# A change to a kernel

A Trainium2 kernel in raw Bass. Each change is traced through the code before it is run; then its result is given, and at the end why.

## The inputs

From the reference program:

~~~python
kernel_name = 'mk_vit_tower_postln_d1_tok_img768_r4_9e1d5a'
~~~

The reference program's inputs, by name, type and shape:

~~~text
x: float32 [16, 3, 64, 64]
L0_tok_W0: float32 [64, 48]
L0_tok_b0: float32 [64]
L0_tok_W1: float32 [64, 192]
L0_tok_b1: float32 [64]
L0_tok_W2: float32 [64, 768]
L0_tok_b2: float32 [64]
L0_tok_Wf: float32 [192, 192]
L0_tok_bf: float32 [192]
L0_tok_idx0: int32 [4096]
L0_tok_idx1: int32 [1024]
L0_tok_idx2: int32 [256]
L0_attn_Wq: float32 [192, 192]
L0_attn_Wk: float32 [192, 192]
L0_attn_Wv: float32 [192, 192]
L0_attn_Wo: float32 [192, 192]
L0_attn_Wg: float32 [192, 192]
L0_attn_lr_weight: float32 [12, 1, 192]
L0_attn_lr_bias: float32 [12, 1]
L0_attn_learnable_token_idx: float32 [16]
L0_attn_norm_weight: float32 [12, 16]
L0_attn_norm_bias: float32 [12, 16]
L0_attn_post_norm_weight: float32 [192]
L0_attn_post_norm_bias: float32 [192]
L0_attn_W1: float32 [12, 16, 64]
L0_attn_b1: float32 [12, 1, 64]
L0_attn_W2: float32 [12, 64, 16]
L0_attn_b2: float32 [12, 1, 16]
L0_ffn_w1: float32 [192, 96]
L0_ffn_b1: float32 [96]
L0_ffn_w2: float32 [96, 8]
L0_ffn_b2: float32 [8]
L0_ffn_down_w: float32 [8, 192, 256]
L0_ffn_down_b: float32 [8, 256]
L0_ffn_up_w: float32 [8, 256, 192]
L0_ffn_gamma: float32 [192]
L0_ffn_beta: float32 [192]
~~~

## The kernel

This version passes the check below. Parts that the changes do not touch are left out, as marked.

~~~python
import numpy as np
import concourse.bass as bass
from concourse import mybir
from contextlib import ExitStack
F32 = mybir.dt.float32
U32 = mybir.dt.uint32
ALU = mybir.AluOpType
ACT = mybir.ActivationFunctionType
AX = mybir.AxisListType.X
P = 128
B, T, W = 16, 256, 192
NH, D, F = 12, 16, 64
# ... lines 13 to 34 left out
def rsqrt(nc, step, own, y, a, x, var, eps, tag, scale=1.0):
    V = nc.vector
# ... lines 37 to 66 left out
def tokenizer(nc, A, hT, LR, ident):
# ... lines 68 to 81 left out
    with ExitStack() as ctx:
# ... lines 83 to 120 left out
        with nc.Block() as block:
# ... lines 122 to 237 left out
                    q = nc.tensor.transpose(pb[:, u * NH:(u + 1) * NH], LE[:, u * P:(u + 1) * P], ident[0:NH, 0:NH])
                q.then_inc(filled, 1)
            @block.scalar
            def _(act):
                def job(k, out, in_, func=ACT.Copy, **kw):
                    act.wait_ge(filled, k + 1)
                    nc.scalar.activation(out, in_, func, **kw).then_inc(act_emptied, 1)
                for k in range(4):
                    job(J_T1 + k, X1T[:, k // 2, (k % 2) * BANK:(k % 2 + 1) * BANK], bank[(J_T1 + k) % NBANK][0:K1, :])
                for k in range(4):
                    job(J_T2 + k, X2T[:, 2 * k:2 * k + 2, :].rearrange("p j n -> p (j n)"),
                        bank[(J_T2 + k) % NBANK][0:K2, :])
                x0 = X0T[:].rearrange("p (b t n) -> p b t n", b=B, t=2)
                for k in range(8):
                    job(J_T0 + k, x0[:, 4 * (k // 2):4 * (k // 2) + 4, k % 2, :],
                        bank[(J_T0 + k) % NBANK][0:K0, :].rearrange("p (b n) -> p b n", b=4))
                act.wait_ge(weights_loaded, 16 * 13)
                for k in range(8):
                    job(J_Y0 + k, YA[0:EMB, k * BANK:(k + 1) * BANK], bank[(J_Y0 + k) % NBANK][0:EMB, :],
                        ACT.Identity, bias=bias01[0:EMB, 0:1])
                for i in range(NS // 2):
                    if i >= 2:
                        act.wait_ge(h_stored[i % 2], 32 * (i // 2))
                    k = J_H + 3 * i
                    job(k, HA[:, i % 2, :], bank[k % NBANK][:, :])
                    job(k + 2, LE[:, i * BANK:(i + 1) * BANK], bank[(k + 2) % NBANK][0:NH, :], ACT.Exp, scale=-1.0)
            @block.vector
            def _(dve):
                dve.wait_ge(weights_loaded, 16 * 13)
                for k in range(2):
                    dve.wait_ge(filled, J_Y1 + k + 1)
                    nc.vector.tensor_scalar(Y1[EMB:P, 8 * k:8 * k + 8, 1:T1 + 1],
                                            bank[(J_Y1 + k) % NBANK][EMB:P, :].rearrange("p (b t) -> p b t", b=8),
                                            bias01[EMB:P, 0:1], None, ALU.add).then_inc(dve_emptied, 1)
                dve.wait_ge(filled, J_Y2 + 1)
                nc.vector.tensor_scalar(Y2[:, :, 1:T2 + 1],
                                        bank[J_Y2 % NBANK][0:EMB, 0:B * T2].rearrange("p (b t) -> p b t", b=B),
                                        bias2[:, 0:1], None, ALU.add).then_inc(dve_emptied, 1)
                for Y, rows, t in ((Y1, slice(EMB, P), T1), (Y2, slice(0, EMB), T2)):
                    if t == T1:
                        dve.wait_ge(dve_emptied, 3)
                    nc.vector.tensor_copy(Y[rows, :, 0:1], Y[rows, :, 1:2]).then_inc(padded, 1)
                    nc.vector.tensor_copy(Y[rows, :, t + 1:t + 2], Y[rows, :, t:t + 1]).then_inc(padded, 1)
                dve.wait_ge(padded, 4)
                nc.vector.tensor_tensor(D1[EMB:P], Y1[EMB:P, :, 1:T1 + 2], Y1[EMB:P, :, 0:T1 + 1],
                                        ALU.subtract).then_inc(padded, 1)
                nc.vector.tensor_tensor(D2[:], Y2[:, :, 1:T2 + 2], Y2[:, :, 0:T2 + 1], ALU.subtract).then_inc(padded, 1)
                dve.wait_ge(padded, 6)
                for Y, Df, rows, t, out in ((Y1, D1, slice(EMB, P), T1, YA), (Y2, D2, slice(0, EMB), T2, YB)):
                    R = T // t
                    o = out[rows, :].rearrange("p (b k r) -> p b k r", b=B, r=R)
                    for r in range(R):
                        w = (r + 0.5) / R - 0.5
                        first = 0 if w < 0 else 1
                        w = w + 1.0 if w < 0 else w
                        q = nc.vector.scalar_tensor_tensor(o[:, :, :, r], Df[rows, :, first:first + t], w,
                                                           Y[rows, :, first:first + t], ALU.mult, ALU.add)
                    q.then_inc(levels_done, 1)
                for i in range(NS // 2):
                    k = J_H + 3 * i + 1
                    if i >= 2:
                        dve.wait_ge(h_stored[i % 2], 32 * (i // 2))
                    dve.wait_ge(filled, k + 1)
                    nc.vector.tensor_copy(HB[0:WB, i % 2, :], bank[k % NBANK][0:WB, :]).then_inc(dve_emptied, 1)
                dve.wait_ge(filled, J_LR + 1)
                nc.vector.tensor_scalar(LR[:], bank[J_LR % NBANK][:, 0:NU * NH], float(D), float(D),
                                        ALU.mult, ALU.add).then_inc(lr_steps, 1)
                dve.wait_ge(lr_steps, 1)
                nc.vector.reciprocal(LR[:], LR[:]).then_inc(lr_steps, 1)
                dve.wait_ge(lr_steps, 2)
SPARE = 3
JOBS = [("attn", 4, "dve"), ("z2", 4, "dve"), ("kqT", 6, "act"), ("z2b", 4, "act"), ("w2", 2, "dve"), ("m1", 3, "dve"),
        ("w2T", 2, "act"), ("gT", 3, "act"), ("proj", 2, "act"), ("gx", 2, "dve"), ("z1", 2, "dve"),
        ("z1b", 2, "dve"), ("w1", 2, "dve"), ("xT", 2, "act"), ("xbT", 2, "act"), ("b1", 2, "dve")]
SLOTS = [f"{n}{i}" for n, k, _ in JOBS for i in range(k)]
READER = {f"{n}{i}": r for n, k, r in JOBS for i in range(k)}
NJ = len(SLOTS)
PADDED = SLOTS + [None] * (-NJ % 4)
NP = len(PADDED)
SLOT_OF = {s: i for i, s in enumerate(PADDED) if s}
# ... lines 318 to 327 stand in the diff
def count_of(engine, job):
    if engine == "act":
        return ACT_STEPS.index(job) + 1
    return DVE_STEPS.index(DVE_OF.get(job, job)) + 1
def scan(nc, A, hT, attn, q_dram, LR, ident):
    with ExitStack() as ctx:
        sb = lambda name, shape: ctx.enter_context(nc.sbuf_tensor(name, shape, F32))
        two = lambda name, shape: [sb(f"{name}_{i}", shape) for i in range(2)]
        sem = lambda name: ctx.enter_context(nc.semaphore(name))
        HD, HF, HP = NH * D, NH * F, NH * P
        block_mask = sb("block_mask", [P, P])
        neg_tril = sb("neg_tril", [P, P])
        neg_last = sb("neg_last", [P, P])
        tok = sb("tok", [P, MB])
        half_last = sb("half_last", [P, 2])
        recip = sb("recip", [P, MB])
        lnw, lnb, lnw2 = sb("lnw", [P, HD]), sb("lnb", [P, HD]), sb("lnw2", [P, HD])
        WqkvA, WqkvB = sb("WqkvA", [P, 3 * W]), sb("WqkvB", [WB, 3 * W])
        w2_small = sb("w2_small", [P, NH // 2, D])
        W1s = two("W1s", [P, HF])
        b1s = two("b1s", [P, HF])
        W2s = two("W2s", [P, HP // 2])
        W2T = two("W2T", [P, HF])
        b2s = two("b2s", [P, HD])
        hA, hB = two("hA", [P, P]), two("hB", [WB, P])
        QKV = sb("QKV", [P, 3 * W])
        K_bd, Q_bd = two("K_bd", [P, HP]), sb("Q_bd", [P, HP])
        KT, QT = sb("KT", [P, HP]), two("QT", [P, HP])
        M1T, M2T = two("M1T", [P, HP]), sb("M2T", [P, HP])
        target, tt = two("target", [P, HD]), sb("tt", [P, HD])
        x, x_sq, arg, th = sb("x", [P, HF]), sb("x_sq", [P, HF]), sb("arg", [P, HF]), sb("th", [P, HF])
        tmp, dg = sb("tmp", [P, HF]), sb("dg", [P, HF])
        X2 = two("X2", [P, HF])
        X2T, XbT = two("X2Tr", [P, HF]), sb("XbT", [P, HF])
        xb, X2b = sb("xb", [P, HF]), sb("X2b", [P, HF])
        Zm, Zb, b2_copy = sb("Zm", [P, HP]), sb("Zb", [P, HP]), sb("b2_copy", [P, HD])
        z, zc, zs, xh, g = sb("z", [P, HD]), sb("zc", [P, HD]), sb("zs", [P, HD]), sb("xh", [P, HD]), sb("g", [P, HD])
        st = sb("st", [P, 8, NH])
        G2, G2bd, GT = two("G2v", [P, HD]), two("G2bd", [P, HP]), sb("GT", [P, HP])
        G1 = sb("G1v", [P, HF])
        out = two("scan_out", [P, HD])
        bank = [ctx.enter_context(nc.psum_tensor(f"scan_bank{i}", [P, BANK], F32)) for i in range(NBANK)]
        consts_loaded, consts_made, state_made = sem("consts_loaded"), sem("consts_made"), sem("state_made")
        pe_filled, act_done, dve_done, pool_done = sem("pe_filled"), sem("act_done"), sem("dve_done"), sem("pool_done")
        h_loaded = [sem("h_loaded0"), sem("h_loaded1")]
        out_stored = [sem("out_stored0"), sem("out_stored1")]
        q_stored, first_projected, first_copied = sem("q_stored"), sem("first_projected"), sem("first_copied")
        done = {"act": act_done, "dve": dve_done}
        per = {"act": len(ACT_STEPS), "dve": len(DVE_STEPS), "pool": len(POOL_STEPS), "pe": NJ}
        class Step:
            def __init__(self, i, c):
                self.i, self.c = i, c
                self.n, self.u, self.p = c % 2, (c - 1) % 2, c % 2
            def at(self, each, k, back=0):
                const = each * (self.c - back) + k
                return const if isinstance(self.i, int) else self.i * (2 * each) + const
        def bank_of(s, job):
            return bank[(s.c * NP + SLOT_OF[job]) % NBANK]
        def act_at(s, name, back=0):
            return s.at(per["act"], ACT_STEPS.index(name) + 1, back)
        def dve_at(s, name, back=0):
            return s.at(per["dve"], DVE_STEPS.index(name) + 1, back)
        def pool_at(s, name, back=0):
            return s.at(per["pool"], POOL_STEPS.index(name) + 1, back)
        def pe_at(s, job, back=0):
            return s.at(NJ, SLOTS.index(job) + 1, back)
        def steps(eng, first, body, last, sign_off=None):
            first(Step(0, 0))
            with eng.Fori(0, NU // 2) as i:
                body(Step(i, 1))
                body(Step(i, 2))
            last(Step(0, NU + 1))
        head = lambda ap, h, n: ap[:, h * n:(h + 1) * n]
        SPLIT = [(0, 2, 4, 6), (1, 3, 5, 7), (8, 10), (9, 11)]
        PLACE = {h: n for n, h in enumerate(h for hs in SPLIT for h in hs)}
        rows_of = lambda h: slice(F * (h % 2), F * (h % 2) + F)
        heads4 = lambda ap: ap.rearrange("p (h n) -> p h n", n=P)
        def split_view(ap, k):
            part = ap[:, 0:8 * P] if k < 2 else ap[:, 8 * P:]
            return part.rearrange("p (h two n) -> p two h n", two=2, n=P)[:, k % 2]
# ... lines 408 to 411 left out
        with nc.Block() as block:
# ... lines 413 to 463 left out
            def _(pe):
# ... lines 465 to 512 left out
                def xT(s):
                    pe.wait_ge(dve_done, dve_at(s, "x2"))
                    transposes(s, "xT", 0, X2[s.n], range(4))
                    transposes(s, "xT", 1, X2[s.n], range(4, 6))
# ... lines 517 to 525 left out
                def attn2(s):
# ... lines 527 to 529 left out
                def z2b(s):
                    pe.wait_ge(dve_done, dve_at(s, "attn3"))
# ... lines 532 to 536 left out
                def w2(s):
                    for k, qs in enumerate((range(4), range(4, 6))):
                        pb = free(s, f"w2{k}")
                        for m, q2 in enumerate(qs):
                            for par in range(2):
                                h = 2 * q2 + par
                                q = nc.tensor.matmul(pb[rows_of(par), m * P:(m + 1) * P], head(X2[s.p], h, F),
# ... lines 544 to 547 left out
                def skip(s, a, b=None):
                    pe.wait_ge(pe_filled, s.at(NJ, SLOTS.index(a)))
                    pe.sem_inc(pe_filled, (SLOTS.index(b) if b else NJ) - SLOTS.index(a))
                def first(s):
                    skip(s, "attn0", "kqT0")
                    kq(s)
                    skip(s, "z2b0", "m10")
                    m1(s)
                    w2T(s)
                    skip(s, "gT0", "proj0")
                    proj(s)
                    skip(s, "gx0", "z10")
                    z1(s)
                    skip(s, "z1b0", "xT0")
                    xT(s)
                    xbT(s)
                    skip(s, "b10")
                def body(s):
                    attn2(s)
# ... lines 567 to 581 left out
                    pe.wait_ge(dve_done, dve_at(s, "gx1"))
# ... lines 583 to 594 left out
                def last(s):
                    attn2(s)
                    skip(s, "z20", "z2b0")
# ... lines 598 to 607 left out
            def _(act):
                def skip(s, a, b=None):
                    act.wait_ge(act_done, s.at(per["act"], ACT_STEPS.index(a)))
                    act.sem_inc(act_done, (ACT_STEPS.index(b) if b else len(ACT_STEPS)) - ACT_STEPS.index(a))
# ... lines 612 to 627 left out
                def first_layer(s):
                    proj(s)
                    act.wait_ge(dve_done, dve_at(s, "z11"))
                    nc.scalar.activation(x_sq[:], x[:], ACT.Square).then_inc(act_done, 1)
                    act.wait_ge(dve_done, dve_at(s, "arg"))
                    nc.scalar.activation(th[:], arg[:], ACT.Tanh, scale=GELU_C).then_inc(act_done, 1)
# ... lines 634 to 640 left out
                def first(s):
                    kq(s)
                    skip(s, "z2b0", "w2T0")
                    wide(s, "w2T", W2T[s.p])
                    skip(s, "gT0", "proj0")
                    first_layer(s)
                    skip(s, "gelu_b", "xT0")
# ... lines 648 to 660 left out
                def last(s):
                    skip(s, "kqT0", "z2b0")
# ... lines 663 to 670 left out
            def _(pool):
                TT = nc.gpsimd.tensor_tensor
                def skip(s, a, b=None):
                    pool.wait_ge(pool_done, s.at(per["pool"], POOL_STEPS.index(a)))
                    pool.sem_inc(pool_done, (POOL_STEPS.index(b) if b else len(POOL_STEPS)) - POOL_STEPS.index(a))
                def step(ins):
                    ins.then_inc(pool_done, 1)
                def masked(dst, src):
                    step(TT(dst[:].rearrange("p (h b d) -> p h b d", h=NH, b=BH),
                            bcast(src.rearrange("p (h d) -> p h d", h=NH), 2, BH),
                            bcast(block_mask[:].rearrange("p (b d) -> p b d", b=BH), 1, NH), ALU.mult))
                def inputs(s):
                    Q, K, V = (QKV[:, k * W:(k + 1) * W] for k in range(3))
                    masked(K_bd[s.n], K)
                    masked(Q_bd, Q)
                    step(TT(tt[:], K, V, ALU.subtract))
                    pool.wait_ge(pool_done, pool_at(s, "t0"))
                    step(TT(tt[:], tt[:], lnb[:], ALU.add))
                    pool.wait_ge(pool_done, pool_at(s, "t1"))
                    step(TT(target[s.n][:], tt[:], lnw[:], ALU.mult))
                def output(s):
                    pool.wait_ge(act_done, act_at(s, "z2b3"))
                    step(TT(Zb[:].rearrange("p (h n) -> p h n", n=P), Zb[:].rearrange("p (h n) -> p h n", n=P),
                            bcast(block_mask[:, :], 1, NH), ALU.mult))
                    by_image = Zb[:].rearrange("p (h b d) -> p h b d", h=NH, b=BH)
                    n = BH
                    for name in ("zb_mask", "zb_half", "zb_quarter"):
                        pool.wait_ge(pool_done, pool_at(s, name))
                        n //= 2
                        if n > 1:
                            step(TT(by_image[:, :, 0:n], by_image[:, :, 0:n], by_image[:, :, n:2 * n], ALU.add))
                        else:
                            step(TT(out[s.p][:].rearrange("p (h d) -> p h d", h=NH), by_image[:, :, 0], by_image[:, :, 1],
                                    ALU.add))
                    pool.wait_ge(pool_done, pool_at(s, "zb_fold"))
                    step(TT(out[s.p][:], out[s.p][:], b2_copy[:], ALU.add))
                def first(s):
                    pool.wait_ge(first_copied, 3)
                    inputs(s)
                    skip(s, "b2_copy")
                def body(s):
                    pool.wait_ge(act_done, act_at(s, "proj1", 1))
                    pool.wait_ge(pe_filled, pe_at(s, "w11", 1))
                    inputs(s)
                    step(nc.gpsimd.tensor_copy(b2_copy[:], b2s[s.p][:]))
                    pool.wait_ge(out_stored[s.p], s.i * 16 + 16)
                    output(s)
                def last(s):
                    skip(s, "k_bd", "b2_copy")
                    step(nc.gpsimd.tensor_copy(b2_copy[:], b2s[s.p][:]))
                    pool.wait_ge(out_stored[s.p], 16 * (NU // 2 + 1))
                    output(s)
                pool.wait_ge(consts_loaded, 16 * (14 + 2 * BH))
                steps(pool, first, body, last)
            @block.vector
            def _(dve):
                def skip(s, a, b=None):
                    dve.wait_ge(dve_done, s.at(per["dve"], DVE_STEPS.index(a)))
                    dve.sem_inc(dve_done, (DVE_STEPS.index(b) if b else len(DVE_STEPS)) - DVE_STEPS.index(a))
                def own(s, name):
                    dve.wait_ge(dve_done, dve_at(s, name))
                def step(ins):
                    ins.then_inc(dve_done, 1)
                V = nc.vector
                by_head = lambda ap: ap.rearrange("p (h d) -> p h d", h=NH)
                stat = lambda k: bcast(st[:, k, :], 2, D)
                def halves(s, job, emit):
                    for k, c in enumerate((slice(0, BANK), slice(BANK, HF))):
                        dve.wait_ge(pe_filled, pe_at(s, f"{job}{k}"))
                        step(emit(c, bank_of(s, f"{job}{k}")[:, 0:c.stop - c.start]))
                def attention(s, banks):
                    for k in banks:
                        dve.wait_ge(pe_filled, pe_at(s, f"attn{k}"))
                        n0 = PLACE[SPLIT[k][0]] * P
                        step(V.scalar_tensor_tensor(heads4(M2T[:, n0:n0 + len(SPLIT[k]) * P]),
                                                    split_bank(bank_of(s, f"attn{k}"), k), 1.0,
                                                    split_mask(neg_tril, k), ALU.add, ALU.mult))
                def diagonal(s, job, fold, dst, b2):
                    for k in range(4):
                        dve.wait_ge(pe_filled, pe_at(s, f"{job}{k}"))
                        step(V.tensor_tensor(split_view(Zm[:], k), split_bank(bank_of(s, f"{job}{k}"), k),
                                             split_mask(block_mask, k), ALU.mult))
                    own(s, f"{job}3")
                    step(V.tensor_reduce(z[:], Zm[:].rearrange("p (h b d) -> p h d b", h=NH, b=BH), AX, ALU.add))
                    own(s, fold)
                    step(V.tensor_tensor(dst, z[:], b2[:], ALU.add))
# ... lines 757 to 763 stand in the diff
                    skip(s, "w10")
                def m1(s):
                    for k in range(3):
                        dve.wait_ge(pe_filled, pe_at(s, f"m1{k}"))
                        step(V.scalar_tensor_tensor(heads4(M1T[s.n][:, k * BANK:(k + 1) * BANK]),
                                                    heads4(bank_of(s, f"m1{k}")[:, :]), 1.0,
                                                    bcast(neg_tril[:, :], 1, 4), ALU.add, ALU.mult))
                def first_layer(s):
                    halves(s, "z1", lambda c, pb: V.tensor_tensor(x[:, c], pb, b1s[s.n][:, c], ALU.add))
                    dve.wait_ge(act_done, act_at(s, "sq"))
                    step(V.tensor_scalar(tmp[:], x_sq[:], GELU_A, 1.0, ALU.mult, ALU.add))
                    own(s, "cube")
                    step(V.tensor_tensor(arg[:], tmp[:], x[:], ALU.mult))
                def x2(s):
                    dve.wait_ge(act_done, act_at(s, "tanh"))
                    step(V.scalar_tensor_tensor(X2[s.n][:], th[:], 1.0, x[:], ALU.add, ALU.mult))
                def body(s):
# ... lines 781 to 792 stand in the diff
                    own(s, "mean")
                    step(V.scalar_tensor_tensor(by_head(zc[:]), stat(0), -1.0 / D, by_head(z[:]), ALU.mult, ALU.add))
                    own(s, "center")
                    step(V.tensor_tensor(zs[:], zc[:], zc[:], ALU.mult))
                    own(s, "square")
                    step(V.tensor_reduce(st[:, 1, :], by_head(zs[:]), AX, ALU.add))
                    own(s, "var")
                    rsqrt(nc, step, lambda name: own(s, name), st[:, 2, :], st[:, 6, :], st[:, 7, :], st[:, 1, :],
                          D * EPS_INNER, "r_")
                    step(V.scalar_tensor_tensor(by_head(xh[:]), by_head(zc[:]), float(D) ** 0.5, stat(2), ALU.mult, ALU.mult))
                    own(s, "xhat")
                    step(V.tensor_tensor(zs[:], xh[:], lnw2[:], ALU.mult))
                    own(s, "gxh0")
                    dve.wait_ge(pool_done, pool_at(s, "t2", 1))
                    step(V.tensor_tensor(g[:], zs[:], target[s.u][:], ALU.add))
                    own(s, "gxh")
                    step(V.tensor_reduce(st[:, 3, :], by_head(g[:]), AX, ALU.add))
                    step(V.tensor_tensor(zs[:], g[:], xh[:], ALU.mult))
                    own(s, "gx_xh")
                    step(V.tensor_reduce(st[:, 4, :], by_head(zs[:]), AX, ALU.add))
                    unit = s.i * (2 * NH) + (s.c - 1) * NH
                    step(V.scalar_tensor_tensor(st[:, 5, :], st[:, 2, :], float(D) ** 0.5, LR[:, bass.ds(unit, NH)],
                                                ALU.mult, ALU.mult))
                    halves(s, "w2", lambda c, pb: V.scalar_tensor_tensor(
                        W2s[s.p][:, c], pb, half_last[:, 0:1], W2s[s.p][:, c], ALU.mult, ALU.add))
                    dve.wait_ge(pool_done, pool_at(s, "b2_copy"))
                    step(V.tensor_tensor(b2s[s.p][:], bank_of(s, "w21")[:, 2 * P:2 * P + HD], b2s[s.p][:], ALU.add))
                    own(s, "lr_rstd")
                    step(V.tensor_tensor(by_head(zc[:]), by_head(xh[:]), stat(4), ALU.mult))
                    step(V.scalar_tensor_tensor(by_head(g[:]), stat(3), -1.0 / D, by_head(g[:]), ALU.mult, ALU.add))
                    own(s, "sub1")
                    step(V.scalar_tensor_tensor(g[:], zc[:], -1.0 / D, g[:], ALU.mult, ALU.add))
                    own(s, "sub2")
                    step(V.tensor_tensor(by_head(G2[s.u][:]), by_head(g[:]), stat(5), ALU.mult))
                    own(s, "g2")
                    step(V.tensor_tensor(G2bd[s.u][:].rearrange("p (h b d) -> p h b d", h=NH, b=BH),
# ... lines 829 to 834 stand in the diff
                    halves(s, "z1b", lambda c, pb: V.tensor_tensor(xb[:, c], pb, b1s[s.u][:, c], ALU.add))
                    x2(s)
                    halves(s, "w1", lambda c, pb: V.scalar_tensor_tensor(
                        W1s[s.u][:, c], pb, half_last[:, 1:2], W1s[s.u][:, c], ALU.mult, ALU.add))
                    halves(s, "b1", lambda c, pb: V.tensor_tensor(b1s[s.u][:, c], pb, b1s[s.u][:, c], ALU.add))
                def last(s):
# ... lines 841 to 847 stand in the diff
                    ins.then_inc(consts_made, 1)
                    made[0] += 1
                    if wait:
                        dve.wait_ge(consts_made, made[0])
                make(V.tensor_tensor(tok[:], tok[:], recip[:], ALU.add))
                make(V.tensor_scalar(tok[:], tok[:], 0.0, None, ALU.max))
                make(V.scalar_tensor_tensor(neg_tril[:].rearrange("p (b k) -> p b k", b=BH),
                                            neg_tril[:].rearrange("p (b k) -> p b k", b=BH), -1.0,
                                            bcast(tok[:, :], 1, BH), ALU.mult, ALU.mult))
                make(V.tensor_scalar(half_last[:, 0:1], tok[:, MB - 1:MB], -0.5, None, ALU.mult))
                make(V.tensor_scalar(half_last[:, 1:2], tok[:, MB - 1:MB], -1.0, None, ALU.mult))
                V.tensor_scalar(neg_last[:], block_mask[:], half_last[:, 1:2], None, ALU.mult).then_inc(state_made, 1)
                for k in range(2):
                    V.tensor_copy(W2s[k][:].rearrange("p (q b d) -> p q b d", q=NH // 2, b=BH),
                                  bcast(w2_small[:], 2, BH)).then_inc(state_made, 1)
                V.tensor_tensor(lnw2[:], lnw[:], lnw[:], ALU.mult).then_inc(state_made, 1)
                for t in (X2T[1], xb, X2[1], G2bd[1], G2[1]):
                    V.memset(t[:], 0.0).then_inc(state_made, 1)
                dve.wait_ge(state_made, 9)
                steps(dve, first, body, last)
GU = 4
NG = NU // GU
def ln_steps(tag):
    return ([f"{tag}bn{j}" for j in range(GU)] + [f"{tag}{x}" for x in ("sum", "diff", "m2", "between", "var")] + rsqrt_steps(tag) + [f"{tag}shift"]
            + [f"{tag}norm{j}" for j in range(GU)])
HEADS = ["i_mean", "i_center", "i_var"] + rsqrt_steps("i_", True)
NORMED = ln_steps("o_") + ["weight", "bias"]
FINAL = ln_steps("h_")
TWO = ["0", "1"]
GPOOL = ["query_beta", "gate_weight", "gate_bias", "xhat", "scale", "attention"]
MDVE = ([f"y{e}_{j}" for e in range(E) for j in range(GU)] + ln_steps("m_")
        + ["gamma", "beta", "residual"] + ln_steps("f_"))
MPE = []
for _e in range(E + 1):
    if _e < E:
        MPE += [f"z{2 * _e}", f"z{2 * _e + 1}"]
    if _e > 0:
        MPE += [f"y{_e - 1}_0", f"y{_e - 1}_1"]
MACT = [f"z{c}" for c in range(EC)]
class Group:
    def __init__(self, i, c):
        self.i, self.c, self.par = i, c, c % 2
    def loads(self, each):
        return self.i * (16 * each) + 16 * each * (self.c // 2 + 1)
    def at(self, names, name, back=0):
        each = len(names)
        return self.i * (2 * each) + each * (self.c + 1 - back) + names.index(name) + 1
    def row(self, n, first=0):
        return bass.ds(self.i * (2 * GU * n) + (self.c * GU * n + first), GU * n)
def groups(eng, body):
    with eng.Fori(0, NG // 2) as i:
        body(Group(i, 0))
        body(Group(i, 1))
def staggered(eng, *parts):
    def round_(group, k=None):
        for delay, do in parts:
            if k is None or 0 <= k - delay < NG:
                do(group(delay))
    for k in (0, 1):
        round_(lambda delay: Group(0, k - delay), k)
    with eng.Fori(0, NG // 2 - 1) as i:
        for c in range(2):
            round_(lambda delay: Group(i, c + 2 - delay))
    for k in (NG, NG + 1):
        round_(lambda delay: Group(0, k - delay), k)
def layer_norm(nc, step, own, src, dst, stats, mv, rs, eps, tag):
    V = nc.vector
    for j in range(GU):
        step(V.bn_stats(stats[:, j, :], src(j)))
    own(f"{tag}bn{GU - 1}")
    mean2, diff, m2, var = (mv[:, k, :] for k in range(4))
    step(V.tensor_tensor(mean2, stats[:, :, 1], stats[:, :, 4], ALU.add))
    step(V.tensor_tensor(diff, stats[:, :, 1], stats[:, :, 4], ALU.subtract))
    step(V.tensor_tensor(m2, stats[:, :, 2], stats[:, :, 5], ALU.add))
    own(f"{tag}m2")
    step(V.scalar_tensor_tensor(diff, diff, 0.25, diff, ALU.mult, ALU.mult))
    own(f"{tag}between")
    step(V.scalar_tensor_tensor(var, m2, 1.0 / W, diff, ALU.mult, ALU.add))
    own(f"{tag}var")
    rsqrt(nc, step, own, rs[:, 0, :], rs[:, 1, :], rs[:, 2, :], var, eps, tag)
# ... lines 928 to 1130 left out
def experts(nc, A, out_dram, h2_dram, H2TA, H2TB):
    with ExitStack() as ctx:
# ... lines 1133 to 1153 left out
        pe_filled, act_done, dve_done = sem("m_pe_filled"), sem("m_act_done"), sem("m_dve_done")
        z_bank = lambda c: bank[c % 4]
        y_bank = lambda e, k: bank[4 + 2 * (e % 2) + k]
        with nc.Block() as block:
# ... lines 1158 to 1261 left out
            def _(dve):
# ... lines 1263 to 1274 left out
                link(V.tensor_tensor(ue(logit), ue(logit), c_(0), ALU.subtract))
# ... lines 1276 to 1379 left out
~~~

## The check

Each version is built for the chip and then run in the instruction-level simulator with its race detector on. The run must end, and the outputs must be finite and agree with the reference within bounds. A version can fail by a data race, a semaphore race, a deadlock, NaN or inf, wrong values, a read of memory that it has not written, or a refusal by the build. The simulator fills memory that was never written with NaN and refuses most reads of bytes that still belong to an earlier tile. The race detector takes semaphore waits and drains, with what follows from them, as order. Queue order serves between TensorE's matmuls and transposes, except in the row-tile case below; on another engine it does not order a compute instruction's write after an earlier compute instruction's read, whatever the distance. It also counts as data races, when nothing orders them, two engines on one PSUM bank and 32-partition quadrant, reads included; two matmuls from different row tiles of one tiling mode into one bank and quadrant; and two Pool instructions in which different Q7 cores both read or both write the same 16 partitions, the cores being counted from each operand's start partition. A wait on an engine's compute instruction covers its earlier compute instructions. Most reads of SBUF or PSUM bytes last written under another tensor's name are refused, padding included.

## Change 1, to the kernel above

~~~diff
--- before.py
+++ after.py
@@ -318,10 +318,10 @@
 PREV = previous_jobs([READER[s] if s else None for s in PADDED])
 ACT_STEPS = ([f"kqT{i}" for i in range(6)] + ["z2b0", "z2b1", "z2b2", "z2b3"]
              + ["w2T0", "w2T1", "gT0", "gT1", "gT2", "proj0", "proj1", "sq", "tanh", "gelu_b", "xT0", "xT1", "xbT0", "xbT1"])
-DVE_STEPS = (["attn0", "attn1", "da", "attn2", "attn3", "db", "dc", "dgelu"]
+DVE_STEPS = (["attn0", "attn1", "da", "attn2", "attn3"]
              + ["z20", "z21", "z22", "z23", "z2_fold", "z2_bias", "mean", "center", "square", "var"] + rsqrt_steps("r_")
              + ["xhat", "gxh0", "gxh", "s1", "gx_xh", "s2", "lr_rstd", "w20", "w21", "b2", "s2_xh", "sub1", "sub2", "g2", "g2_bd"]
-             + ["m10", "m11", "m12", "gx0", "gx1", "z10", "z11", "cube", "arg"]
+             + ["m10", "m11", "m12", "db", "dc", "dgelu", "gx0", "gx1", "z10", "z11", "cube", "arg"]
              + ["z1b0", "z1b1", "x2", "w10", "w11", "b10", "b11"])
 POOL_STEPS = ["k_bd", "q_bd", "t0", "t1", "t2", "b2_copy", "zb_mask", "zb_half", "zb_quarter", "zb_fold", "out"]
 DVE_OF = {"w21": "b2"}
@@ -757,7 +757,7 @@
                 def first(s):
                     skip(s, "attn0", "m10")
                     m1(s)
-                    skip(s, "gx0", "z10")
+                    skip(s, "db", "z10")
                     first_layer(s)
                     skip(s, "z1b0", "x2")
                     x2(s)
@@ -781,12 +781,6 @@
                     attention(s, (0, 1))
                     step(V.tensor_scalar(tmp[:], x_sq[:], GELU_D, GELU_C, ALU.mult, ALU.add))
                     attention(s, (2, 3))
-                    own(s, "da")
-                    step(V.scalar_tensor_tensor(tmp[:], th[:], 1.0, tmp[:], ALU.subtract, ALU.mult))
-                    own(s, "db")
-                    step(V.tensor_tensor(tmp[:], tmp[:], X2[s.u][:], ALU.mult))
-                    own(s, "dc")
-                    step(V.scalar_tensor_tensor(dg[:], th[:], 1.0, tmp[:], ALU.add, ALU.subtract))
                     diagonal(s, "z2", "z2_fold", z[:], b2s[s.u])
                     own(s, "z2_bias")
                     step(V.tensor_reduce(st[:, 0, :], by_head(z[:]), AX, ALU.add))
@@ -829,6 +823,11 @@
                                          bcast(by_head(G2[s.u][:]), 2, BH),
                                          bcast(block_mask[:].rearrange("p (b d) -> p b d", b=BH), 1, NH), ALU.mult))
                     m1(s)
+                    step(V.scalar_tensor_tensor(tmp[:], th[:], 1.0, tmp[:], ALU.subtract, ALU.mult))
+                    own(s, "db")
+                    step(V.tensor_tensor(tmp[:], tmp[:], X2[s.u][:], ALU.mult))
+                    own(s, "dc")
+                    step(V.scalar_tensor_tensor(dg[:], th[:], 1.0, tmp[:], ALU.add, ALU.subtract))
                     halves(s, "gx", lambda c, pb: V.scalar_tensor_tensor(G1[:, c], pb, 0.5, dg[:, c], ALU.mult, ALU.mult))
                     first_layer(s)
                     dve.wait_ge(act_done, act_at(s, "gelu_b", 1))
@@ -841,7 +840,7 @@
                     attention(s, (0, 1))
                     skip(s, "da", "attn2")
                     attention(s, (2, 3))
-                    skip(s, "db")
+                    skip(s, "z20")
                 dve.wait_ge(consts_loaded, 16 * (14 + 2 * BH))
                 made = [0]
                 def make(ins, wait=True):
~~~

### Trace

1. Hunks in order.
 - `DVE_STEPS`: `db`, `dc`, `dgelu` move from after `attn3` to after `m12`; counts on `dve_done` shift.
 - `first`: `skip(s, "gx0", "z10")` becomes `skip(s, "db", "z10")`.
 - `body`, early: `own(s, "da")`, the three gelu-derivative instructions and two `own` waits leave; they touch `tmp`, `th`, `X2[s.u]`, `dg`.
 - `body`, later: the three instructions and the waits on `db` and `dc` return between `m1(s)` and `halves(s, "gx", ...)`.
 - `last`: `skip(s, "db")` becomes `skip(s, "z20")`.
 - No shape, bank, allocation or operand changes.

2. Do list and emission agree? In `body` the order is attn0, attn1, da, attn2, attn3, then z20 to z23 and on to g2_bd, m10 to m12, db, dc, dgelu, gx0, gx1, z10. The list now says the same. Each name gives one increment, so the count at each step equals index + 1.

3. Do the skips agree? In `first`, after `m1` the count is `index("m12") + 1 = index("db")`; `skip` waits for that and adds `index("z10") - index("db")` = 5, for db, dc, dgelu, gx0, gx1. In `last`, da occupies index 2, attn3 index 4, and z20 index 5. `skip(s, "z20")` waits for 5 steps and adds the rest. `attention` supplies attn2 and attn3 before it. The totals per step stay equal, so no stall arises here.

4. Is `tmp` from `da` complete before `db` reads it, now that `own(s, "da")` is gone? `diagonal` runs `own(s, "z23")`, whose target lies above da, and a wait covers earlier instructions of the engine. Later waits, such as `own(s, "g2")`, stand between too. That closes it.

5. Are `th`, `x_sq` and `X2[s.u]` still intact at the later point? The next `th` is written by ACT after `dve_at(s, "arg")`, and `x_sq` after `dve_at(s, "z11")`; both counts lie above dgelu. For c = 1, `x2(s)` writes `X2[1]` while `dc` reads `X2[0]`; for c = 2 the parities swap. The `cube` write to `tmp` follows the wait on ACT `sq`, which itself waited for z11, so dgelu's read of `tmp` is finished by then.

6. Are the moved instructions ordered among themselves? `own(s, "db")` stands before `dc` and `own(s, "dc")` before dgelu. Each read of `tmp` is therefore covered.

7. Now the consumer of `dg`. The producer is `V.scalar_tensor_tensor(dg[:], th[:], 1.0, tmp[:], ALU.add, ALU.subtract)`. The next DVE instruction is gx0: `V.scalar_tensor_tensor(G1[:, c], pb, 0.5, dg[:, c], ALU.mult, ALU.mult)`. Between them `halves` emits only `dve.wait_ge(pe_filled, pe_at(s, "gx0"))`. No `own(s, "dgelu")` appears. In the old place, `own(s, "z23")` and the many later waits covered dgelu before gx0.

8. Could the `pe_filled` wait imply that dgelu has completed? Slots: attn 0–3, z2 4–7, kqT 8–13, z2b 14–17, w2 18–19, m1 20–22, w2T 23–24, gT 25–27, proj 28–29, gx 30–31. With 8 banks, gx0 reuses the bank of slot 22, `m12`, and gx1 that of slot 23, `w2T0`, which ACT reads. Thus bank reuse requires at most m12 on the DVE, one step short of db. The PE body lines issuing gx are left out; the printed ones show no wait on dgelu there, and the matmul result does not use `dg`.

9. Does DVE queue order suffice? The Trainium skill's VectorE page says the pipeline DRAIN does not make a same-engine read after write safe without a semaphore, and reports stale reads. The check likewise takes semaphore waits and drains as order. For c = 1, dgelu's write of `dg` columns 0 to HF−1 and gx0's read of columns 0 to BANK−1 overlap with nothing ordering them. gx1 reads the rest under the same kind of wait, so it is exposed too. Both body copies and every trip repeat this.

10. The next trip's write of `dg` comes after gx0 and gx1 through `own(s, "z23")` of that step, so the reverse hazard is closed. PE's `wait_ge(dve_done, dve_at(s, "gx1"))` keeps a valid count.

11. Ranking: the counts, skips and `tmp` chain hold. The unordered `dg` write and read occur in the first `body` pass on every schedule, ahead of any output comparison. The forecast is a data race on `dg`, subject only to the unseen PE lines.

Verdict before the run: it fails with a data race (chance of passing: 4 in 100).

### Result

The version failed with a data race.

~~~text
RaceCondition: Single-core race (core 0)
READ(dg) without proper synchronization with prior op WRITE(dg) which is DVE instruction #109, but this READ is only synchronized with DVE instructions through #108.
Prior Instruction I-2508 : DVE TensorScalarPtr wait:S[dve_done]>=R[DVE_tmp_2505] out=[dt.float32@dg_set:[[768, 128], [1, 768]]] in=[dt.float32@th_set:[[768, 128], [1, 768]], 1, dt.float32@tmp_set:[[768, 128], [1, 768]]] op0=AluOpType.add reverse0=False op1=AluOpType.subtract reverse1=False apply_transpose=False is_tensor_scalar_addr=False is_scalar_tensor_tensor=True is_tensor_tensor_scan=False negate_second_output=False  update:S[dve_done]++1
Current Instruction I-2512 : DVE TensorScalarPtr wait:S[pe_filled]>=R[DVE_tmp_2509] out=[dt.float32@G1v_set:[[768, 128], [1, 512]]] in=[dt.float32@scan_bank2_set:[[512, 128], [1, 512]], 0.5, dt.float32@dg_set:[[768, 128], [1, 512]]] op0=AluOpType.mult reverse0=False op1=AluOpType.mult reverse1=False apply_transpose=False is_tensor_scalar_addr=False is_scalar_tensor_tensor=True is_tensor_tensor_scan=False negate_second_output=False  update:S[dve_done]++1
~~~

## Trying a fix

Step 7 found this fault. I-2508, DVE instruction #109, is dgelu's write of `dg`; I-2512 is gx0's read, which waits only on `pe_filled` and is synchronized with the DVE through #108, which is `dc`. A wait on `dgelu` before `halves` covers gx0 and gx1.

~~~diff
--- before.py
+++ after.py
@@ -829,4 +829,5 @@
                     own(s, "dc")
                     step(V.scalar_tensor_tensor(dg[:], th[:], 1.0, tmp[:], ALU.add, ALU.subtract))
+                    own(s, "dgelu")
                     halves(s, "gx", lambda c, pb: V.scalar_tensor_tensor(G1[:, c], pb, 0.5, dg[:, c], ALU.mult, ALU.mult))
                     first_layer(s)
~~~

`own(s, "dgelu")` waits for the count that the preceding instruction itself brings, so it cannot stall, and it adds no increment, so every list index and skip stays right. It orders the whole write of `dg` before both reads, in both body copies. The `tmp`, `th` and `X2` orders hold as traced. The remaining risk is a left-out PE or ACT line that relied on the old place of the moved steps. Chance of passing: 94 in 100.

The patched version passed the check.

The run confirms that the wait on `dgelu` closes the race on `dg` and that the moved steps, counts and skips pass the check; the patched version was not run on a chip. The patch cures the fault: it adds only the order that gx0 and gx1 need, and keeps the change whole. The printed lines show no other place to mend. The forecast's doubt about left-out PE or ACT lines did not come true in the check.

## Why change 1 failed

The deciding rule is the check's: a DVE read of what an earlier DVE instruction wrote needs a semaphore wait or a drain, because queue order on that engine does not serve. In the starting kernel the same lines stood before `diagonal`, whose `own(s, "z23")` and the later waits covered `dgelu`. The move took that cover away.

For the chip, the Trainium skill's VectorE page says DRAIN does not make a same-engine read after write safe. Its stale `tensor_copy` case concerns a writer's last columns, and one intervening DVE op removed it. Here gx0 reads the first 512 of 768 columns and gx1 comes one op later, so harm on a chip is not settled (not run).

The trace in hindsight. The verdict before the run was right. Steps 7 to 9 decided it, and they hold: no wait on `dgelu` before gx0, `pe_filled` not implying it, and DVE queue order not serving. The 44 jobs put gx0 of c = 1, slot 30, in bank 74 mod 8 = 2, which agrees with `scan_bank2`.

Step 8 rested on the left-out PE lines that issue gx and on an unprinted `NBANK`; the failing run settles the first doubt, since the read had no order after `dgelu`. The patched version passed, which confirms that the counts, skips and `tmp` chain of steps 2 to 6 do not fail the check.

To carry over. When a DVE instruction is moved later, list the waits between its old place and its consumer, and check that one of those that remain between its new place and the consumer, or a new wait or drain, still covers its completion; a wait on another engine's semaphore does so only if the increments it counts are ordered after the writer's completion, directly or through further engines.
